# A change to a kernel

A Trainium2 kernel in raw Bass. Each change is traced through the code before it is run; then its result is given, and at the end why.

## The inputs

From the reference program:

~~~python
kernel_name = 'mk_prb_d1_jaxref_r8_ddfff2'
_drawn_inputs = setup_inputs
def setup_inputs(seed: int=0):
    np.random.seed(seed)
    _w = jnp.asarray
    def _L0_attn_setup():
        import jax, jax.numpy as jnp
        import numpy as np
        D_MODEL = 128
        N_HEADS = 16
        HEAD_DIM = D_MODEL // N_HEADS
        ROPE_BASE = 10000.0
        def _rope(q, k):
            S, Dh = (q.shape[1], q.shape[-1])
            inv_freq = 1.0 / ROPE_BASE ** (jnp.arange(0, Dh, 2, dtype=jnp.float32) / Dh)
            t = jnp.arange(S, dtype=jnp.float32)
            freqs = jnp.outer(t, inv_freq)
            emb = jnp.concatenate([freqs, freqs], axis=-1)
            cos = jnp.cos(emb)[None, :, None, :]
            sin = jnp.sin(emb)[None, :, None, :]
            def rotate_half(v):
                v1, v2 = (v[..., :Dh // 2], v[..., Dh // 2:])
                return jnp.concatenate([-v2, v1], axis=-1)
            return (q * cos + rotate_half(q) * sin, k * cos + rotate_half(k) * sin)
        key = jax.random.key(seed)
        ks = jax.random.split(key, 5)
        B, S = (1, 512)
        scale = 1.0 / np.sqrt(D_MODEL)
        x = jax.random.normal(ks[0], (B, S, D_MODEL), dtype=jnp.float32)
        Wq = jax.random.normal(ks[1], (D_MODEL, D_MODEL), dtype=jnp.float32) * scale
        Wk = jax.random.normal(ks[2], (D_MODEL, D_MODEL), dtype=jnp.float32) * scale
        Wv = jax.random.normal(ks[3], (D_MODEL, D_MODEL), dtype=jnp.float32) * scale
        Wo = jax.random.normal(ks[4], (D_MODEL, D_MODEL), dtype=jnp.float32) * scale
        return {'x': x, 'Wq': Wq, 'Wk': Wk, 'Wv': Wv, 'Wo': Wo}
    _L0_attn_in = _L0_attn_setup()
    def _L0_ffn_setup():
        import jax, jax.numpy as jnp
        import numpy as np
        B, N, C, F, E, K = (2, 256, 128, 512, 8, 2)
        key = jax.random.key(seed)
        k = jax.random.split(key, 6)
        xavier1 = float(np.sqrt(6.0 / (C + F)))
        xavier2 = float(np.sqrt(6.0 / (F + C)))
        return {'x': jax.random.normal(k[0], (B, N, C), dtype=jnp.float32), 'router_w': jax.random.normal(k[1], (E, C), dtype=jnp.float32) * 0.01, 'w1': jax.random.uniform(k[2], (E, F, C), dtype=jnp.float32, minval=-xavier1, maxval=xavier1), 'b1': jnp.zeros((E, F), dtype=jnp.float32), 'w2': jax.random.uniform(k[3], (E, C, F), dtype=jnp.float32, minval=-xavier2, maxval=xavier2), 'b2': jnp.zeros((E, C), dtype=jnp.float32)}
    _L0_ffn_in = _L0_ffn_setup()
    _d = {'L0_attn_x': _L0_attn_in['x'], 'L0_attn_Wq': _L0_attn_in['Wq'], 'L0_attn_Wk': _L0_attn_in['Wk'], 'L0_attn_Wv': _L0_attn_in['Wv'], 'L0_attn_Wo': _L0_attn_in['Wo'], 'L0_ffn_router_w': _L0_ffn_in['router_w'], 'L0_ffn_w1': _L0_ffn_in['w1'], 'L0_ffn_b1': _L0_ffn_in['b1'], 'L0_ffn_w2': _L0_ffn_in['w2'], 'L0_ffn_b2': _L0_ffn_in['b2']}
    _x0 = _d['L0_attn_x']
    _d['L0_attn_x'] = jax.random.normal(jax.random.fold_in(jax.random.key(seed), 1), (4, 1024, 128), dtype=_x0.dtype)
    del _x0
    return _d
def setup_inputs(seed=0):
    import zlib
    import numpy as np
    out = dict(_drawn_inputs(seed))
    spreads = {'L0_ffn_b1': (0.0, 0.1), 'L0_ffn_b2': (0.0, 0.1)}
    factors = {}
    for name, (base, spread) in spreads.items():
        noise = np.random.default_rng([zlib.crc32(name.encode()), seed]).standard_normal(out[name].shape)
        drawn = base * np.exp(spread * noise) if base else spread * noise
        out[name] = jnp.asarray(drawn.astype(out[name].dtype))
    for name, factor in factors.items():
        out[name] = (out[name] * factor).astype(out[name].dtype)
    return out
~~~

## The kernel

This version passes the check below. Parts that the changes do not touch are left out, as marked.

~~~python
from contextlib import ExitStack
import concourse.bass as bass
from concourse import mybir
F32 = mybir.dt.float32
BF16 = mybir.dt.bfloat16
F32R = mybir.dt.float32r
I32 = mybir.dt.int32
ACT = mybir.ActivationFunctionType
ALU = mybir.AluOpType
AX_X = mybir.AxisListType.X
P = 128
B, S, C = 4, 1024, 128
T = S // P
NT = B * T
H, DH = 16, 8
HG = 4
G = H // HG
UNITS = B * G
E, F = 8, 512
FC = F // P
HALF = 512
CK = HALF // P
PARTS = 2
KROWS = PARTS * PARTS * DH
KALL = KROWS + 2
HALF_P = P // 2
PAIRS = HG // 2
# ... lines 28 to 30 left out
SLOTS = 2 * B * S
ROUND = P
TILES = SLOTS // P + E
WIDE = F + FC + F
GOT = 8
LAST = UNITS - G
class Steps:
    def __init__(self, eng, sem, base=0):
        self.eng, self.sem, self.base, self.n = eng, sem, base, 0
    def done(self, ins):
        ins.then_inc(self.sem, 1)
        self.n += 1
    def settle(self):
        self.eng.wait_ge(self.sem, self.base + self.n)
def past(n):
    return not (isinstance(n, int) and n == 0)
# ... lines 47 to 68 left out
def more_sequences(b):
    return not isinstance(b, int) or b + 1 < B
# ... lines 71 to 74 left out
def piece_width(qb, c):
    return min((qb + 1) * P - c * HALF, HALF)
# ... lines 77 to 86 left out
def block_program(nc, x, w_projs, router, w_experts, b2, rope_t, consts, masks, out,
                  parts_d, zero_rows_d, heads_d, slots_in_d, slots_out_d, sums_d):
    ctx = ExitStack()
    with ctx:
        def sb(name, shape, dt=F32):
            return ctx.enter_context(nc.sbuf_tensor(name, shape, dt))
        def psum(name, shape):
            return ctx.enter_context(nc.psum_tensor(name, shape, F32))
        def sem(name):
            return ctx.enter_context(nc.semaphore(name))
        ITEMS, STEPS = max_items(), attention_steps()
        NI, NS = len(ITEMS), len(STEPS)
# ... lines 99 to 114 stand in the diff
        cos_s, sin_s = tabs[:, 0, :], tabs[:, 1, :]
        b2_blk = tabs[:].rearrange("p a (t c) -> p (a t) c", c=C)
        w_proj = sb("w_proj", [P, 7, C])
        w_router = sb("w_router", [P, E])
        v_all = sb("v_all", [P, UNITS, T, HG * DH])
        logits = sb("logits", [P, NT, E])
        rt = [staged[:, 0, i * NT * E:(i + 1) * NT * E].rearrange(
# ... lines 122 to 125 left out
        gates = logits
# ... lines 127 to 132 left out
        NMASK = 3 * P + HALF_P
        NCONST = 3 * P + E + NT * E + TILES
        const_s = sb("const_s", [P, NCONST])
        ident = const_s[:, 0:P]
# ... lines 137 to 140 left out
        masks_b = sb("masks_b", [P, NMASK], BF16)
        pick_b = [masks_b[:, i * P:(i + 1) * P] for i in range(2)]
        hide_b = [masks_b[:, 2 * P:3 * P], masks_b[:, 3 * P:3 * P + HALF_P]]
        before_b = sb("before_b", [P, P], BF16)
        ones_b = sb("ones_b", [P, P], BF16)
        chosen_b = rt2[3].bitcast(BF16)[:, 0:NT * E]
        eps_s = sb("eps_s", [P, 1])
        table_s = sb("table_s", [P, 2])
        stacks = [sb(f"stack{i}", [P, 2, PAIRS, S], F32R) for i in range(4)]
# ... lines 150 to 164 stand in the diff
        w_s = [staged[:, i, :] for i in range(2)]
        hid = [q_high[:][:, i * F:(i + 1) * F] for i in range(2)]
        yst = [k_high[:][:, i * C:(i + 1) * C] for i in range(4)]
        got = [k_high[:][:, (4 + i) * C:(5 + i) * C] for i in range(GOT)]
# ... lines 169 to 171 left out
        over_last, heads_last = probs[0][:, 0, :], probs[0][:, 1, :]
        bank = ctx.enter_context(nc.psum_tensor("bank", [P, 8, HALF], F32))
        pair = [bank[:, 2 * i:2 * i + 2, :].rearrange("p a b -> p (a b)") for i in range(4)]
        st = [bank[:, i, :] for i in range(3)]
# ... lines 176 to 184 stand in the diff
        scoresT_made probs_made diag_seen diag_masked probs_used v_staged heads_copied """
        names += """experts_loaded w1_free w1_staged w2_free w2_staged xT_made xT_ready
        h_made hid_low hid_high y_made y_copied
# ... lines 188 to 194 stand in the diff
        y_stored = [sem(f"y_stored{i}") for i in range(4)]
        gathered = [sem(f"gathered{i}") for i in range(GOT)]
        late_loaded = [sem(f"late_loaded{i}") for i in range(B)]
        mrow_stored = [sem(f"mrow_stored{i}") for i in range(2)]
        stack_loaded = [sem(f"stack_loaded{i}") for i in range(4)]
        last_loaded = [sem(f"last_loaded{c}") for c in range(2)]
        heads_stored = [sem(f"heads_stored{i}") for i in range(2)]
# ... lines 202 to 209 left out
        assert AT_START + sum(TILES_OF_STEP_0[:TURN]) == NI
        plan_0 = [[(1, AT_START + sum(TILES_OF_STEP_0[:j]) + i) for i in range(n)] if j < TURN else plan[j]
# ... lines 212 to 217 stand in the diff
        INVERTS = {4: 0, 5: 1, 7: 2}
        TRANSFERS = [[1, 0, 0, 11, 2, 1, 0, 2]] * 2 + [[1, 0, 0, 12, 2, 1, 0, 2]] + [[1, 0, 0, 9, 2, 0, 0, 0]]
# ... lines 220 to 230 left out
        def _(sp):
            def load_x(b):
                sp.dma_start(x_all[:, b * T:(b + 1) * T, :],
                             x[b * S:(b + 1) * S, :].rearrange("(t p) c -> p t c", p=P)).then_inc(x_loaded[b], 16)
            load_x(0)
            sp.dma_start(const_s[:], consts).then_inc(s["const_loaded"], 16)
            sp.dma_start(masks_s, masks).then_inc(s["masks_loaded"], 16)
            sp.dma_start(w_proj[:], w_projs).then_inc(s["w_loaded"], 16)
            sp.dma_start(w_router[:], router).then_inc(s["w_loaded"], 16)
            load_x(1)
            for n in range(2):
                sp.dma_start(tabs[:, n, :], rope_t[n:n + 1, :, :].broadcast_to([H, DH, S])
# ... lines 243 to 262 stand in the diff
                        "o (h g) a d s -> g (o a d) h s", g=2)[g]
                    sp.dma_start((qstk, kstk)[n][r][g][at * DH:(at + count) * DH, :, :].bitcast(F32), src
                                 ).then_inc(stack_loaded[r], 16)
                for g in range(2):
                    rows(1, g, 0, 0, 2)
                    rows(0, g, 0, 0, 2)
                    rows(0, g, 2, 0, 2)
                    rows(1, g, 2, 1, 1)
                    rows(1, g, 3, 0, 1)
                    sp.dma_start(qstk[r][g][KROWS:KALL, :, :].bitcast(F32).rearrange("n h s -> n (h s)"), zero_rows_d
                                 ).then_inc(stack_loaded[r], 16)
# ... lines 274 to 366 left out
            def store_tile(j, r):
                sp.wait_ge(s["y_copied"], j + 1)
                sp.dma_start(slots_out_d[bass.ds(j * P, P), :], yst[r]).then_inc(y_stored[r], 16)
# ... lines 370 to 377 left out
                for j in range(4):
                    load_tile(j, j)
# ... lines 380 to 405 stand in the diff
            for c in range(2):
                store_last(c)
            sp.wait_ge(s["out_stored"], 16 * (B + 1))
        @block.gpsimd
# ... lines 410 to 447 stand in the diff
            def scatter(n):
                k2, t = divmod(n, NT)
                pool.indirect_dma_start(out=slots_in_d, out_offset=bass.IndirectOffsetOnAxis(
# ... lines 451 to 463 left out
            def unit(u, r):
                for n, (c, kb, q0) in enumerate(STEPS):
                    if kb >= 4 * c:
# ... lines 467 to 477 left out
                        if isinstance(u, int):
                            for i in share_of(TRANSFERS, r, d):
                                scatter(i) if u < G else gather(i)
            def before_last():
                for r in range(4):
# ... lines 483 to 541 stand in the diff
                    if n >= 3 or past(u):
                        act.wait_ge(s["probs_used"], u * NS + n - 2)
# ... lines 544 to 548 left out
            def tile_T(j, r):
                act.wait_ge(s["xT_made"], j + 1)
                nc.scalar.copy(xtT[r % 2], ms[r % 2][:, 2 * P:3 * P]).then_inc(s["xT_ready"], 1)
# ... lines 552 to 571 left out
            def experts():
                act.wait_ge(s["experts_loaded"], 16)
# ... lines 574 to 580 stand in the diff
            unit(LAST, 0, LEAD)
            experts()
# ... lines 583 to 586 left out
        def _(dve):
            v = nc.vector
            def row_stats(b):
                dve.wait_ge(x_loaded[b], 16)
                for t in range(b * T, (b + 1) * T):
                    last = v.bn_stats(halves[:, t, :], x_all[:, t, :])
                last.then_inc(s["ln_halves"], 1)
                dve.wait_ge(s["ln_halves"], b + 1)
                for t in range(b * T, (b + 1) * T):
# ... lines 596 to 641 stand in the diff
            def step(ins):
                k.done(ins)
                k.settle()
            em = em8.unsqueeze(1).broadcast_to([P, NT, E])
            m0, m1, one1, one2 = rt
            dve.wait_ge(s["logits_copied"], B)
            dve.wait_ge(s["const_loaded"], 16)
            dve.wait_ge(s["xn_ready"], B)
            step(v.reduce_max(r_s[:, 0, :], logits[:], AX_X))
            v.tensor_tensor(m0, logits[:], wide(r_s[:, 0, :]), ALU.subtract).then_inc(s["rt_shifted"], 1)
            dve.wait_ge(s["rt_exped"], 1)
# ... lines 653 to 664 left out
            v.tensor_tensor(chosen_b, one1.rearrange(flat), one2.rearrange(flat), ALU.add
                            ).then_inc(s["chosen_ready"], 1)
            step(v.scalar_tensor_tensor(r_s[:, 0, :], share[:, 0, :], 1e-9, share[:, 1, :], ALU.add, ALU.add))
            step(v.reciprocal(r_s[:, 1, :], r_s[:, 0, :]))
            step(v.tensor_tensor(share[:], share[:], r_s[:, 1, :].unsqueeze(1).broadcast_to([P, 2, NT]), ALU.mult))
            step(v.tensor_tensor(gates[:], one1, wide(share[:, 0, :]), ALU.mult))
# ... lines 671 to 685 stand in the diff
                v.tensor_tensor(m[:, :, 1, :], m[:, :, 1, :], m[:, :, 2, :], ALU.min).then_inc(s["max_joined"], 1)
                dve.wait_ge(s["max_joined"], u + 1)
                least = m[:, :, 0:2, :].rearrange("p (h g) a t -> p g h (a t)", g=2)
                neg = mneg[r % 2][:, 0:2 * HG * T].rearrange("p (g n h t) -> p n g h t", g=2, n=2, h=PAIRS)
                for g in range(2):
                    last = v.tensor_copy(neg[:, 0, g, :, :].bitcast(F32R), least[:, g, :, :])
                last.then_inc(s["mneg_ready"], 1)
                dve.wait_ge(s["mneg_ready"], 2 * u + 1)
                for g in range(2):
                    last = v.tensor_tensor(neg[:, 1, g, :, :].bitcast(F32R), least[:, g, :, :], neg[:, 0, g, :, :],
                                           ALU.subtract)
                last.then_inc(s["mneg_ready"], 1)
# ... lines 698 to 703 stand in the diff
                v.tensor_copy(mrow[r % 2][:], src).then_inc(s["scores_read"], 1)
# ... lines 705 to 752 left out
                v.tensor_tensor(a, ms[(UNITS * MI + b) % 2], a, ALU.add).then_inc(s["scores_read"], 1)
# ... lines 754 to 782 left out
            def experts():
                dve.wait_ge(s["experts_loaded"], 16)
# ... lines 785 to 791 stand in the diff
            total, upto, place, _ = rt2
            et = "p (e t) -> p e t"
            earlier = bank[:, 0, 0:NT * E].rearrange("p (t e) -> p t e", e=E)
            inblock = bank[:, 0, NT * E:2 * NT * E].rearrange("p (t e) -> p e t", e=E)
            dve.wait_ge(s["counted"], 1)
# ... lines 797 to 816 left out
            dve.wait_ge(s["v_made"], B)
            step(v.tensor_tensor(below, r_e[:, 1, :].unsqueeze(1).broadcast_to([P, TILES, E]),
                                 starts.unsqueeze(2).broadcast_to([P, TILES, E]), ALU.is_le))
# ... lines 820 to 826 stand in the diff
            all_units(dve, unit, None, experts)
# ... lines 828 to 835 left out
            v.tensor_tensor(heads_last, oraw[1], over_last, ALU.mult).then_inc(s["att_ready"], 1)
            for c in range(2):
                dve.wait_ge(s["proj_made"], B + c)
                dve.wait_ge(s["combined"], 2 * NT)
                t0 = (B - 1) * T + c * CK
                a = acc[:, t0:t0 + CK, :].rearrange("p t c -> p (t c)")
                at = ms[(UNITS * MI + B - 1) % 2][:, c * HALF:(c + 1) * HALF]
                v.tensor_tensor(a, at, a, ALU.add).then_inc(s["scores_read"], 1)
# ... lines 844 to 891 stand in the diff
                if not (isinstance(u, int) and u * MI + n < 2):
                    pe.wait_ge(s["scores_read"], u * MI + n - 1)
                for i, (qb, c, _) in enumerate(subs):
                    w = piece_width(qb, c)
                    diagonal = qb // CK == c
                    for g in range(2):
                        col = g * HALF + i * w
                        last = mm(at[:, col:col + w], qstk[r][g][:, hp, qb * P:(qb + 1) * P],
                                  kstk[r][g][:, hp, c * HALF:c * HALF + w], start=True, stop=not diagonal)
                    if diagonal:
                        for k in range(2):
                            for g in range(2):
                                col = g * HALF + i * w + w - P + k * HALF_P
                                rows = slice(g * HALF_P, (g + 1) * HALF_P)
                                last = mm(at[:, col:col + P - k * HALF_P], pick_b[k][rows, :], hide_b[k][rows, :],
                                          start=False, stop=k == 1)
                last.then_inc(s["scores_made"], 1)
# ... lines 909 to 922 left out
            def products(u, r, n):
# ... lines 924 to 931 left out
                for h in range(HG):
                    last = mm(pv[32 * h:32 * h + 32, q0:HALF], vst[r % 2][:, kb, h, :], probs[n % 3][:, h, q0:HALF],
                              start=kb == 0, stop=kb == 4 * c + 3)
                last.then_inc(s["probs_used"], 1)
            def unit(u, r):
                for j in range(NS):
# ... lines 938 to 953 left out
                    if isinstance(u, int) and (u, j) in PROJECTS:
                        project(PROJECTS[u, j])
            LOADS = 2 * 6
# ... lines 957 to 963 stand in the diff
                pe.wait_ge(s["w1_staged"], j + 1)
                for f in range(FC):
                    col = f * P if f < 2 else HALF + (f - 2) * P
                    last = mm(at[:, col:col + P], w_s[r % 2][:, f * P:(f + 1) * P], xtT[r % 2],
                              start=True, stop=True)
                    if f % 2:
                        last.then_inc(s["h_made"], 1)
            def turn_tile(j, r):
# ... lines 972 to 974 left out
                nc.tensor.transpose(ms[r % 2][:, 2 * P:3 * P], xt[r % 4], ident).then_inc(s["xT_made"], 1)
            def results(j, r):
# ... lines 977 to 981 left out
                for f in range(FC):
                    last = mm(pv[:, 0:C], hid[r % 2][:, f * P:(f + 1) * P],
# ... lines 984 to 1002 left out
            def project(b):
                at = ms[(UNITS * MI + b) % 2]
                pe.wait_ge(s["att_ready"], b + 1)
                pe.wait_ge(s["scores_read"], UNITS * MI + b - 1)
                pe.wait_ge(s["b2_loaded"], 16 * (NT // 2))
                for c in range(2):
                    ps = at[:, c * HALF:(c + 1) * HALF]
                    bias_rows(ps, b, c)
                    for t in range(CK):
                        col = (c * CK + t) * P
# ... lines 1013 to 1031 stand in the diff
                for h in range(HG):
                    score(0, 0, n, h)
# ... lines 1034 to 1036 left out
            mm(st[0], sum_rows, oraw[1], start=True, stop=True).then_inc(s["sums_spread"], 1)
            at = ms[(UNITS * MI + B - 1) % 2]
            pe.wait_ge(s["scores_read"], UNITS * MI + B - 2)
            for c, n in ((0, H), (1, H - HG)):
                pe.wait_ge(s["att_ready"], B + c)
                ps = at[:, c * HALF:(c + 1) * HALF]
                bias_rows(ps, B - 1, c)
                for t in range(CK):
                    col = (c * CK + t) * P
                    last = mm(ps[:, t * C:(t + 1) * C], heads_s[B - 1][0:n * DH, col:col + P],
# ... lines 1047 to 1050 left out
            for t in range(CK):
                last = mm(ps[:, t * C:(t + 1) * C], heads_last[:, t * P:(t + 1) * P], w_proj[:, 6, :],
# ... lines 1053 to 1071 left out
        np.eye(P), np.triu(np.ones((P, P)), k=1),
# ... lines 1073 to 1096 left out
    args.append(nc.dram_tensor("parts_d", (2, UNITS, HG, PARTS, DH, S), F32, kind="Internal").ap())
    args.append(nc.dram_tensor("zero_rows_d", (2, PAIRS * S), F32, kind="Internal").ap())
    args.append(nc.dram_tensor("heads_d", (UNITS, HG, DH + 1, S), F32, kind="Internal").ap())
    args.append(nc.dram_tensor("slots_in_d", (TILES * P, C), F32, kind="Internal").ap())
# ... lines 1101 to 1105 left out
~~~

## The check

Each version is built for the chip and then run in the instruction-level simulator with its race detector on. The run must end, and the outputs must be finite and agree with the reference within bounds. A version can fail by a data race, a semaphore race, a deadlock, NaN or inf, wrong values, a read of memory that it has not written, or a refusal by the build. The simulator fills memory that was never written with NaN and refuses most reads of bytes that still belong to an earlier tile.

## Change 1, to the kernel above

~~~diff
--- before.py
+++ after.py
@@ -99,16 +99,15 @@
         MI = NI + 1
         early = sb("early", [P, E * WIDE])
         x_all = early[:, 0:NT * C].rearrange("p (t c) -> p t c", c=C)
-        tq, tk, qr, kr = (early[:, NT * C + i * S:NT * C + (i + 1) * S] for i in range(4))
         xn_all = sb("xn_all", [P, NT, C])
         acc = xn_all
         tiles_s = sb("tiles_s", [P, T, C])
-        xn = tiles_s[:]
         staged = sb("staged", [P, 2, WIDE])
         halves = staged[:, 1, 0:6 * NT].rearrange("p (t n) -> p t n", n=6)
         mean_var = staged[:, 1, 6 * NT:8 * NT].rearrange("p (t n) -> p t n", n=2)
         std, rstd = (staged[:, 1, i * NT:(i + 1) * NT] for i in (8, 9))
         xnT = sb("xnT", [P, S])
+        xnTs = [xnT[:], tiles_s[:].rearrange("p t c -> p (t c)")]
         q_high = sb("q_high", [P, S])
         k_high = sb("k_high", [P, 3 * HALF])
         tabs = sb("tabs", [P, 2, S])
@@ -150,15 +149,19 @@
         qstk = [[t[g * HALF_P:(g + 1) * HALF_P, 0, :, :] for g in range(2)] for t in stacks]
         kstk = [[t[g * HALF_P:(g + 1) * HALF_P, 1, :, :] for g in range(2)] for t in stacks]
         probs = [sb(f"probs{i}", [P, HG, HALF]) for i in range(3)]
-        masks_s = probs[0][:].rearrange("p h q -> p (h q)")[:, 0:NMASK]
-        ones_rows = probs[1][0:2, :, :].rearrange("n h q -> n (h q)")
-        zero_rows = probs[2][0:2, :, :].rearrange("n h q -> n (h q)")
-        zeros = probs[2][:, 0, 0:C]
+        spare = [t[:].rearrange("p h q -> p (h q)") for t in probs]
+        masks_s = spare[0][:, 0:NMASK]
+        zeros = const_s[:, P:2 * P]
+        turned_q, turned_k, rope_q, rope_k = (
+            [early[:, NT * C + i * S:NT * C + (i + 1) * S], spare[i // 2][:, i % 2 * S:(i % 2 + 1) * S]]
+            for i in range(4))
+        high_q, high_k = [q_high[:], spare[2][:, 0:S]], [k_high[:, 0:S], spare[2][:, S:2 * S]]
         vst = [sb(f"vst{i}", [P, T, HG, 32]) for i in range(2)]
         oraw = [xnT[:, i * HALF:(i + 1) * HALF] for i in range(2)]
         mx = [sb(f"mx{i}", [P, HG, 3, CK]) for i in range(2)]
         mneg = [sb(f"mneg{i}", [P, P]) for i in range(2)]
         mrow = [sb(f"mrow{i}", [2 * HG * T, P]) for i in range(2)]
+        zero_rows, one_rows = (mrow[i][0:2, :].unsqueeze(1).broadcast_to([2, PAIRS * T, P]) for i in range(2))
         gT = tiles_s[:, 6:8, :]
         xt = [tiles_s[:, i, :] for i in range(4)]
         xtT = [tiles_s[:, 4 + i, :] for i in range(2)]
@@ -176,9 +179,9 @@
         pv = bank[:, 3, :]
         ms = [pair[2], pair[3]]
         names = """const_loaded w_loaded tab_loaded eps_ready table_loaded consts_ready pool_step
-        ln_halves ln_stats ln_std ln_rstd xn_ready xn_kept xnT_made xnT_ready
-        q_made qs_made k_made ks_made q_used qs_used k_used ks_used roped
-        q_first k_first q_split k_split stack_cleared ones_loaded zeros_stored masks_loaded v_made v_copied logits_made logits_copied """
+        ln_halves ln_stats ln_std ln_rstd xn_ready xnT_made xnT_ready
+        q_made qs_made k_made ks_made q_used qs_used k_used ks_used roped ones_ready rows_zero rows_ready
+        q_first k_first q_split k_split stack_cleared zeros_stored masks_loaded v_made v_copied logits_made logits_copied """
         names += """rt_step rt_shifted rt_exped chosen_ready counted gT_made routed
         zeros_ready slots_zeroed scattered """
         names += """scores_made scores_read mneg_ready max_joined
@@ -188,7 +191,7 @@
         acc_loaded b2_zeroed b2_loaded combined sums_loaded sums_inverted att_ready sums_spread over_made
         proj_made out_stored"""
         s = {n: sem(n) for n in names.split()}
-        parts_written = [sem(f"{n}_parts_written") for n in "qk"]
+        parts_written = [[sem(f"{n}_parts_written{i}") for i in range(2)] for n in "qk"]
         x_loaded = [sem(f"x_loaded{b}") for b in range(B)]
         sums_stored = [sem(f"sums_stored{b}") for b in range(B)]
         xt_loaded = [sem(f"xt_loaded{i}") for i in range(4)]
@@ -212,6 +215,15 @@
                   for j, n in enumerate(TILES_OF_STEP_0)]
         def plan_of(u, j):
             return (plan_0 if isinstance(u, int) and u == 0 else plan)[j]
+        PREPARED = {(2, "k"): 1, (2, "ks"): 1, (2, "v"): 1, (3, "logits"): 1, (3, "q"): 1, (3, "qs"): 1, (3, "k"): 1,
+                    (3, "ks"): 1, (3, "v"): 1}
+        def items_at(b, stage):
+            keys = list(PREPARED)
+            if (b, stage) not in PREPARED:
+                return range(0)
+            first = sum(PREPARED[k] for k in keys[:keys.index((b, stage))])
+            return range(first, first + PREPARED[b, stage])
+        WARM = [28, 30, 1, 6, 16]
         HALFWAY = (LAST + 1) * MI + sum(ahead == 2 for step in plan for ahead, _ in step)
         PROJECTS = {(LAST + 3, 2): 0, (LAST + 3, 5): 1, (LAST + 3, 8): 2}
         FINISHES = {(LAST + 2, 11): 0, (LAST + 3, 2): 1, (LAST + 3, 5): 2}
@@ -243,20 +255,21 @@
                              ).then_inc(s["tab_loaded"], 16)
             for b in range(2, B):
                 load_x(b)
-            def keep_rows(b):
-                sp.wait_ge(s["xn_ready"], b + 1)
-                sp.dma_start(xn_all[:, b * T:(b + 1) * T, :], xn).then_inc(s["xn_kept"], 16)
             def keep_parts(b):
-                for n, (ready, tiles) in enumerate(((s["q_split"], (q_high[:], qr)), (s["k_split"], (k_high[:, 0:S], kr)))):
-                    sp.wait_ge(ready, b + 1)
-                    for a in range(PARTS):
-                        sp.dma_start(parts_d[n, b * G:(b + 1) * G, :, a, :, :].rearrange("g h d s -> (g h) d s"),
-                                     tiles[a]).then_inc(parts_written[n], 16)
-            def load_ones():
-                for t in kstk:
-                    for g in range(2):
-                        sp.dma_start(t[g][KROWS:KALL, :, :].bitcast(F32).rearrange("n h s -> n (h s)"), ones_rows
-                                     ).then_inc(s["ones_loaded"], 16)
+                for first, n, part, tile in (("q_first", 0, 0, high_q[b % 2]), ("k_first", 1, 0, high_k[b % 2]),
+                                             ("q_split", 0, 1, rope_q[b % 2]), ("k_split", 1, 1, rope_k[b % 2])):
+                    sp.wait_ge(s[first], b + 1)
+                    sp.dma_start(parts_d[n, b * G:(b + 1) * G, :, part, :, :].rearrange("g h d s -> (g h) d s"), tile
+                                 ).then_inc(parts_written[n][b % 2], 16)
+            def load_ones(i):
+                sp.wait_ge(s["stack_cleared"], i + 1)
+                for g in range(2):
+                    sp.dma_start(kstk[i][g][KROWS:KALL, :, :].bitcast(F32).rearrange("n h (t q) -> n (h t) q", q=P), one_rows
+                                 ).then_inc(stack_loaded[i], 16)
+            def zero_slots(i):
+                tiles = slice(i * TILES // 4, (i + 1) * TILES // 4)
+                sp.dma_start(slots_in_d.rearrange("(j p) c -> p j c", p=P)[:, tiles, :],
+                             zeros.unsqueeze(1).broadcast_to([P, TILES // 4, C])).then_inc(s["slots_zeroed"], 16)
             def load_stacks(u, r):
                 def rows(n, g, at, part, count):
                     src = parts_d[n, bass.ds(u, 1), :, part:part + count, :, :].rearrange(
@@ -380,26 +393,25 @@
             def experts():
                 all_tiles(sp, tile)
                 store_tile(TILES - 1, (TILES - 1) % 4)
-            keep_rows(0)
+            sp.wait_ge(s["rows_ready"], 1)
+            sp.dma_start(zero_rows_d.rearrange("n (t q) -> n t q", q=P), zero_rows).then_inc(s["zeros_stored"], 16)
             for b in range(B):
-                if more_sequences(b):
-                    keep_rows(b + 1)
                 keep_parts(b)
-                if b == 1:
-                    sp.wait_ge(s["consts_ready"], 1)
-                    sp.wait_ge(s["stack_cleared"], len(stacks))
-                    load_ones()
-                    sp.dma_start(zero_rows_d, zero_rows).then_inc(s["zeros_stored"], 16)
+                if b == 0:
+                    for written in parts_written:
+                        sp.wait_ge(written[0], 16 * PARTS)
+                if b == 0:
                     sp.wait_ge(s["zeros_stored"], 16)
-                    for written in parts_written:
-                        sp.wait_ge(written, 16 * PARTS)
-                if b:
-                    load_stacks(b - 1, b - 1)
-            sp.wait_ge(s["zeros_ready"], 1)
-            sp.dma_start(slots_in_d.rearrange("(j p) c -> p j c", p=P),
-                         zeros.unsqueeze(1).broadcast_to([P, TILES, C])).then_inc(s["slots_zeroed"], 16)
+                if b < 3:
+                    load_ones(b)
+                    load_stacks(b, b)
+                if b == 0:
+                    sp.wait_ge(s["zeros_ready"], 1)
+                zero_slots(b)
+            load_ones(3)
             for written in parts_written:
-                sp.wait_ge(written, 16 * PARTS * B)
+                for i in range(2):
+                    sp.wait_ge(written[i], 16 * PARTS * 2)
             store_max_rows(0, 0)
             all_units(sp, unit, before_tiles, experts)
             store_out(B - 2)
@@ -410,38 +422,39 @@
         def _(pool):
             k = Steps(pool, s["pool_step"])
             pool.memset(eps_s[:], EPS).then_inc(s["eps_ready"], 1)
-            pool.memset(probs[2][:], 0.0).then_inc(s["zeros_ready"], 1)
-            pool.wait_ge(s["zeros_ready"], 1)
+            pool.memset(ones_b[:], 1.0).then_inc(s["ones_ready"], 1)
             def split(b):
-                for n, (used, used2, t, r, first, split_done, high) in enumerate((
-                        ("q_used", "qs_used", tq, qr, "q_first", "q_split", q_high[:]),
-                        ("k_used", "ks_used", tk, kr, "k_first", "k_split", k_high[:, 0:S]))):
+                i = b % 2
+                for n, (used, used2, t, r) in enumerate((("q_used", "qs_used", turned_q[i], rope_q[i]),
+                                                         ("k_used", "ks_used", turned_k[i], rope_k[i]))):
                     pool.wait_ge(s[used], b + 1)
                     pool.wait_ge(s[used2], b + 1)
                     pool.tensor_tensor(r, r, t, ALU.add).then_inc(s["roped"], 1)
-                    pool.wait_ge(s["roped"], 2 * b + n + 1)
+                for first, r, high, split_done in (("q_first", rope_q[i], high_q[i], "q_split"),
+                                                   ("k_first", rope_k[i], high_k[i], "k_split")):
+                    pool.wait_ge(s["roped"], 2 * b + 2)
                     pool.wait_ge(s[first], b + 1)
                     pool.tensor_tensor(r.bitcast(F32R), r, high, ALU.subtract).then_inc(s[split_done], 1)
-            pool.wait_ge(s["const_loaded"], 16)
-            pool.wait_ge(s["masks_loaded"], 16)
-            k.done(pool.tensor_copy(masks_b[:], masks_s))
-            k.settle()
-            k.done(pool.tensor_copy(before_b[:], const_s[:, P:2 * P]))
-            k.settle()
-            k.done(pool.memset(ones_b[:], 1.0))
-            k.settle()
-            k.done(pool.memset(ones_rows, 1.0))
-            k.settle()
+            pool.memset(mrow[0][:], 0.0).then_inc(s["rows_zero"], 1)
+            pool.wait_ge(s["rows_zero"], 1)
+            pool.memset(mrow[1][:], 1.0).then_inc(s["rows_ready"], 1)
             for i in range(2):
                 k.done(pool.memset(mneg[i][:], 0.0))
                 k.settle()
-            pool.sem_inc(s["consts_ready"], 1)
             for i in range(2):
                 k.done(pool.memset(vst[i][:], 0.0))
                 k.settle()
                 k.done(pool.memset(vst[i][:, :, :, DH:DH + 1], 1.0))
                 k.settle()
-            with pool.Fori(0, B) as b:
+            pool.wait_ge(s["const_loaded"], 16)
+            k.done(pool.tensor_copy(before_b[:], const_s[:, P:2 * P]))
+            k.settle()
+            pool.memset(zeros, 0.0).then_inc(s["zeros_ready"], 1)
+            pool.wait_ge(s["masks_loaded"], 16)
+            k.done(pool.tensor_copy(masks_b[:], masks_s))
+            k.settle()
+            pool.sem_inc(s["consts_ready"], 1)
+            for b in range(B):
                 split(b)
             pool.wait_ge(s["k_split"], B)
             pool.memset(b2_blk, 0.0).then_inc(s["b2_zeroed"], 1)
@@ -483,59 +496,61 @@
                     pool.wait_ge(y_stored[r], 16 * TILES // 4)
             pool.wait_ge(s["v_copied"], B)
             stage_v(0, 0)
-            pool.wait_ge(s["slots_zeroed"], 16)
+            pool.wait_ge(s["slots_zeroed"], 16 * 4)
             pool.wait_ge(s["routed"], 1)
-            pool.wait_ge(s["xn_kept"], 16 * B)
+            pool.wait_ge(s["xn_ready"], B)
             all_units(pool, unit, None, before_last)
         @block.scalar
         def _(act):
-            def roots(begin, end):
-                act.wait_ge(s["ln_stats"], end)
-                t = slice(begin * T, end * T)
+            def roots(b):
+                act.wait_ge(s["ln_stats"], b + 1)
+                t = slice(b * T, (b + 1) * T)
                 nc.scalar.activation(std[:, t], mean_var[:, t, 1], ACT.Sqrt, bias=eps_s[:]).then_inc(s["ln_std"], 1)
             def turned(b):
                 act.wait_ge(s["xnT_made"], b + 1)
-                if past(b):
-                    act.wait_ge(s["v_made"], b)
-                nc.scalar.copy(xnT[:], pair[0]).then_inc(s["xnT_ready"], 1)
-            def sequence(b):
+                if b >= 2:
+                    act.wait_ge(s["v_made"], b - 1)
+                nc.scalar.copy(xnTs[b % 2], pair[0]).then_inc(s["xnT_ready"], 1)
+            def keep_logits(b):
                 act.wait_ge(s["logits_made"], b + 1)
-                nc.scalar.copy(logits[:, bass.ds(b * T, T), :],
-                               pair[2][:, 0:T * E].rearrange("p (t e) -> p t e", e=E)).then_inc(s["logits_copied"], 1)
+                nc.scalar.copy(logits[:, b * T:(b + 1) * T, :],
+                               pair[0][:, 0:T * E].rearrange("p (t e) -> p t e", e=E)).then_inc(s["logits_copied"], 1)
+            def keep_values(b):
                 act.wait_ge(s["v_made"], b + 1)
-                nc.scalar.copy(v_all[:, bass.ds(b * G, G), :, :].rearrange("p g t e -> p t g e"),
+                nc.scalar.copy(v_all[:, b * G:(b + 1) * G, :, :].rearrange("p g t e -> p t g e"),
                                pair[1].rearrange("p (t g e) -> p t g e", t=T, g=G)).then_inc(s["v_copied"], 1)
-                if more_sequences(b):
-                    turned(b + 1)
-                else:
-                    act.wait_ge(s["rt_shifted"], 1)
-                    nc.scalar.activation(rt[1], rt[0], ACT.Exp).then_inc(s["rt_exped"], 1)
-                if past(b):
-                    act.wait_ge(parts_written[0], 16 * PARTS * b)
-                act.wait_ge(s["roped"], 2 * b + 1)
-                nc.scalar.copy(q_high[:].bitcast(F32R), qr).then_inc(s["q_first"], 1)
-                if past(b):
-                    act.wait_ge(parts_written[1], 16 * PARTS * b)
-                act.wait_ge(s["roped"], 2 * b + 2)
-                nc.scalar.copy(k_high[:, 0:S].bitcast(F32R), kr).then_inc(s["k_first"], 1)
+            def high(b, n):
+                tile, r, first = ((high_q, rope_q, "q_first"), (high_k, rope_k, "k_first"))[n]
+                if b >= 2:
+                    act.wait_ge(parts_written[n][b % 2], 16 * PARTS)
+                act.wait_ge(s["roped"], 2 * b + n + 1)
+                nc.scalar.copy(tile[b % 2].bitcast(F32R), r[b % 2]).then_inc(s[first], 1)
             def clear_stack(i):
                 nc.scalar.copy(stacks[i][:].rearrange("p a h s -> p (a h s)"),
                                zeros[:, 0:1].broadcast_to([P, 2 * PAIRS * S])).then_inc(s["stack_cleared"], 1)
             act.wait_ge(s["eps_ready"], 1)
             nc.scalar.activation(table_s[:, 0:1], eps_s[:], ACT.Sqrt).then_inc(s["table_loaded"], 1)
-            roots(0, 1)
-            roots(1, 2)
+            roots(0)
+            roots(1)
+            turned(0)
+            keep_logits(0)
+            roots(2)
             act.wait_ge(s["zeros_ready"], 1)
             clear_stack(0)
-            turned(0)
-            roots(2, B)
-            for i in range(1, len(stacks)):
-                clear_stack(i)
-            nc.scalar.activation(table_s[:, 1:2], eps_s[:], ACT.Exp).then_inc(s["table_loaded"], 1)
-            sequence(0)
-            with act.Fori(1, B - 1) as b:
-                sequence(b)
-            sequence(B - 1)
+            for b in range(B):
+                high(b, 0)
+                keep_values(b)
+                if b + 1 < B:
+                    turned(b + 1)
+                if b == 0:
+                    roots(3)
+                    nc.scalar.activation(table_s[:, 1:2], eps_s[:], ACT.Exp).then_inc(s["table_loaded"], 1)
+                high(b, 1)
+                if b + 1 < B:
+                    keep_logits(b + 1)
+                    clear_stack(b + 1)
+            act.wait_ge(s["rt_shifted"], 1)
+            nc.scalar.activation(rt[1], rt[0], ACT.Exp).then_inc(s["rt_exped"], 1)
             def unit(u, begin=0, end=NS):
                 for n in range(begin, end):
                     c, kb, q0 = STEPS[n]
@@ -574,7 +589,8 @@
                 stage_w1(0, 0)
                 tile_T(0, 0)
                 all_tiles(act, tile)
-            act.wait_ge(s["slots_zeroed"], 16)
+            for written in parts_written:
+                act.wait_ge(written[1], 16 * PARTS * 2)
             unit(0)
             with act.Fori(1, LAST) as u:
                 unit(u)
@@ -596,46 +612,69 @@
                     last = v.bn_aggr(mean_var[:, t, :], halves[:, t, :])
                 last.then_inc(s["ln_stats"], 1)
             def normalise(b):
-                dve.wait_ge(s["ln_std"], b + 1 if isinstance(b, int) and b == 0 else 3)
-                cols = bass.ds(b * T, T)
+                dve.wait_ge(s["ln_std"], b + 1)
+                cols = slice(b * T, (b + 1) * T)
                 v.reciprocal(rstd[:, cols], std[:, cols]).then_inc(s["ln_rstd"], 1)
                 dve.wait_ge(s["ln_rstd"], b + 1)
-                if past(b):
-                    dve.wait_ge(s["xnT_made"], b)
-                    dve.wait_ge(s["xn_kept"], 16 * b)
-                for t in range(T):
-                    col = bass.ds(b * T + t, 1)
-                    last = v.tensor_scalar(xn[:, t, :],
-                                           x_all[:, col, :].rearrange("p o c -> p (o c)"),
-                                           mean_var[:, col, 0], rstd[:, col], ALU.subtract, ALU.mult)
+                for t in range(b * T, (b + 1) * T):
+                    last = v.tensor_scalar(xn_all[:, t, :], x_all[:, t, :], mean_var[:, t, 0:1], rstd[:, t:t + 1],
+                                           ALU.subtract, ALU.mult)
                 last.then_inc(s["xn_ready"], 1)
             def cosine(b, made, used, ps, t, n):
                 dve.wait_ge(s[made], b + 1)
-                if past(b):
-                    dve.wait_ge(s["roped"], 2 * b + n - 2)
-                v.tensor_tensor(t, ps, cos_s, ALU.mult).then_inc(s[used], 1)
+                if b >= 2:
+                    dve.wait_ge(s["roped"], 2 * (b - 2) + n)
+                v.tensor_tensor(t[b % 2], ps, cos_s, ALU.mult).then_inc(s[used], 1)
             def sine(b, made, used, written, ps, r):
                 dve.wait_ge(s[made], b + 1)
-                if past(b):
-                    dve.wait_ge(written, 16 * PARTS * b)
-                v.tensor_tensor(r, ps, sin_s, ALU.mult).then_inc(s[used], 1)
-            def sequence(b):
-                cosine(b, "q_made", "q_used", pair[1], tq, 1)
-                if more_sequences(b):
-                    normalise(b + 1)
-                sine(b, "qs_made", "qs_used", parts_written[0], pair[2], qr)
-                cosine(b, "k_made", "k_used", pair[3], tk, 2)
-                sine(b, "ks_made", "ks_used", parts_written[1], pair[0], kr)
+                if b >= 2:
+                    dve.wait_ge(written[b % 2], 16 * PARTS)
+                v.tensor_tensor(r[b % 2], ps, sin_s, ALU.mult).then_inc(s[used], 1)
+            def cos_q(b):
+                cosine(b, "q_made", "q_used", pair[1], turned_q, 1)
+            def sin_q(b):
+                sine(b, "qs_made", "qs_used", parts_written[0], pair[0], rope_q)
+            def cos_k(b):
+                cosine(b, "k_made", "k_used", pair[1], turned_k, 2)
+            def sin_k(b):
+                sine(b, "ks_made", "ks_used", parts_written[1], pair[0], rope_k)
+            def read_item(u, r, n):
+                hp, subs = ITEMS[n]
+                qb, c, a = subs[0]
+                w = piece_width(qb, c)
+                dve.wait_ge(s["scores_made"], u * MI + n + 1)
+                src = ms[(r * MI + n) % 2].rearrange("p (g k) -> p g k", g=2)[:, :, 0:len(subs) * w]
+                to = mx[r % 2][:, 2 * hp:2 * hp + 2, a:a + len(subs), qb % CK]
+                v.tensor_reduce(to, src.rearrange("p g (a k) -> p g a k", k=w), AX_X, ALU.max, negate=True
+                                ).then_inc(s["scores_read"], 1)
+            def early_items(b, stage):
+                for n in items_at(b, stage):
+                    read_item(0, 0, n)
             row_stats(0)
             normalise(0)
             row_stats(1)
+            normalise(1)
+            dve.wait_ge(s["tab_loaded"], 16 * 2)
+            cos_q(0)
             row_stats(2)
+            sin_q(0)
+            normalise(2)
+            cos_k(0)
             row_stats(3)
-            dve.wait_ge(s["tab_loaded"], 16 * 2)
-            sequence(0)
-            with dve.Fori(1, B - 1) as b:
-                sequence(b)
-            sequence(B - 1)
+            sin_k(0)
+            for b in range(1, B):
+                early_items(b, "logits")
+                cos_q(b)
+                early_items(b, "q")
+                sin_q(b)
+                early_items(b, "qs")
+                if b == 1:
+                    normalise(3)
+                cos_k(b)
+                early_items(b, "k")
+                sin_k(b)
+                early_items(b, "ks")
+                early_items(b, "v")
             k = Steps(dve, s["rt_step"])
             def wide(t):
                 return t.unsqueeze(2).broadcast_to([P, NT, E])
@@ -671,15 +710,6 @@
             step(v.tensor_tensor(m1, one2, wide(share[:, 1, :]), ALU.mult))
             v.tensor_tensor(gates[:], gates[:], m1, ALU.add).then_inc(s["chosen_ready"], 1)
             dve.wait_ge(s["consts_ready"], 1)
-            def read_item(u, r, n):
-                hp, subs = ITEMS[n]
-                qb, c, a = subs[0]
-                w = piece_width(qb, c)
-                dve.wait_ge(s["scores_made"], u * MI + n + 1)
-                src = ms[(r * MI + n) % 2].rearrange("p (g k) -> p g k", g=2)[:, :, 0:len(subs) * w]
-                to = mx[r % 2][:, 2 * hp:2 * hp + 2, a:a + len(subs), qb % CK]
-                v.tensor_reduce(to, src.rearrange("p g (a k) -> p g a k", k=w), AX_X, ALU.max, negate=True
-                                ).then_inc(s["scores_read"], 1)
             def split_max(u, r):
                 dve.wait_ge(s["scores_read"], u * MI + NI)
                 m = mx[r % 2]
@@ -698,6 +728,11 @@
             def copy_rows(u, r):
                 dve.wait_ge(s["scores_made"], u * MI + MI)
                 dve.wait_ge(s["mneg_ready"], 2 * u + 2)
+                if isinstance(u, int) and u == 0:
+                    dve.wait_ge(s["zeros_stored"], 16)
+                if isinstance(u, int) and u == 1:
+                    for i in range(4):
+                        dve.wait_ge(stack_loaded[i], 32 + 12 * 16)
                 if not isinstance(u, int) or u >= 2:
                     dve.wait_ge(mrow_stored[r % 2], 32 * u if r % 2 == 0 else 32 * (u - 1))
                 src = ms[(r * MI + NI) % 2][0:2 * HG * T, 0:P]
@@ -785,7 +820,7 @@
                 stage_w2(0, 0, expert_of(0))
                 all_tiles(dve, tile)
                 copy_y(TILES - 1, (TILES - 1) % 4)
-            for n in range(NI):
+            for n in range(sum(PREPARED.values()), NI):
                 read_item(0, 0, n)
             split_max(0, 0)
             copy_rows(0, 0)
@@ -820,7 +855,6 @@
             step(v.reduce_sum(ends, below, AX_X))
             step(v.tensor_scalar(expert[:], ends, float(E - 1), None, ALU.min))
             dve.wait_ge(s["gT_made"], 1)
-            dve.wait_ge(s["xn_kept"], 16 * B)
             v.tensor_copy(gT.rearrange("p a b -> p (a b)"), bank[:, 1, 0:2 * P]).then_inc(s["routed"], 1)
             for n in range(AT_START):
                 read_item(1, 1, n)
@@ -844,48 +878,66 @@
         @block.tensor
         def _(pe):
             mm = nc.tensor.matmul
-            pe.wait_ge(s["const_loaded"], 16)
-            pe.wait_ge(s["w_loaded"], 16 * 2)
-            def sequence(b):
+            def keep_warm(n, to):
+                for _ in range(n):
+                    mm(bank[:, to, :], ones_b[:], ones_b[:].unsqueeze(1).broadcast_to([P, CK, P]), start=True, stop=True)
+            def turn_rows(b):
                 pe.wait_ge(s["xn_ready"], b + 1)
-                if past(b):
+                if b:
                     pe.wait_ge(s["ks_used"], b)
                 for t in range(T):
-                    last = nc.tensor.transpose(pair[0][:, t * P:(t + 1) * P], xn[:, t, :], ident)
+                    last = nc.tensor.transpose(pair[0][:, t * P:(t + 1) * P], xn_all[:, b * T + t, :], ident)
                 last.then_inc(s["xnT_made"], 1)
+            def project_rows(b, w, ps, made):
+                for c in range(2):
+                    last = mm(pair[ps][:, c * HALF:(c + 1) * HALF], w_proj[:, w, :],
+                              xnTs[b % 2][:, c * HALF:(c + 1) * HALF], start=True, stop=True)
+                last.then_inc(s[made], 1)
+            def early_items(b, stage):
+                for n in items_at(b, stage):
+                    if n == 0:
+                        pe.wait_ge(stack_loaded[0], stack_count(0, 0))
+                        pe.wait_ge(s["consts_ready"], 1)
+                    score_item(0, 0, n)
+            def sequence(b):
                 pe.wait_ge(s["xnT_ready"], b + 1)
-                for w, ps, made, free in ((0, 1, "q_made", "v_copied"), (1, 2, "qs_made", "logits_copied"),
-                                          (2, 3, "k_made", "k_used"), (3, 0, "ks_made", None)):
-                    if free and past(b):
-                        pe.wait_ge(s[free], b)
-                    for c in range(2):
-                        last = mm(pair[ps][:, c * HALF:(c + 1) * HALF], w_proj[:, w, :],
-                                  xnT[:, c * HALF:(c + 1) * HALF], start=True, stop=True)
-                    last.then_inc(s[made], 1)
-                pe.wait_ge(s["qs_used"], b + 1)
                 for t in range(T):
-                    last = mm(pair[2][:, t * E:(t + 1) * E], xnT[:, t * P:(t + 1) * P], w_router[:],
+                    last = mm(pair[0][:, t * E:(t + 1) * E], xnTs[b % 2][:, t * P:(t + 1) * P], w_router[:],
                               start=True, stop=True)
                 last.then_inc(s["logits_made"], 1)
+                early_items(b, "logits")
+                if b:
+                    pe.wait_ge(s["v_copied"], b)
+                project_rows(b, 0, 1, "q_made")
+                early_items(b, "q")
+                pe.wait_ge(s["logits_copied"], b + 1)
+                project_rows(b, 1, 0, "qs_made")
+                early_items(b, "qs")
                 pe.wait_ge(s["q_used"], b + 1)
+                project_rows(b, 2, 1, "k_made")
+                early_items(b, "k")
+                pe.wait_ge(s["qs_used"], b + 1)
+                project_rows(b, 3, 0, "ks_made")
+                early_items(b, "ks")
+                pe.wait_ge(s["k_used"], b + 1)
                 for t in range(T):
-                    last = mm(pair[1][:, t * C:(t + 1) * C], xnT[:, t * P:(t + 1) * P], w_proj[:, 4, :],
+                    last = mm(pair[1][:, t * C:(t + 1) * C], xnTs[b % 2][:, t * P:(t + 1) * P], w_proj[:, 4, :],
                               start=True, stop=True)
                 last.then_inc(s["v_made"], 1)
-            sequence(0)
-            with pe.Fori(1, B) as b:
-                sequence(b)
-            pe.wait_ge(s["ks_used"], B)
-            pe.wait_ge(s["consts_ready"], 1)
-            pe.wait_ge(s["chosen_ready"], 1)
-            mm(bank[:, 0, 0:NT * E], before_b[:], chosen_b, start=True, stop=True)
-            mm(bank[:, 0, NT * E:2 * NT * E], ones_b[:], chosen_b, start=True, stop=True).then_inc(s["counted"], 1)
-            pe.wait_ge(s["chosen_ready"], 2)
-            for a in range(2):
-                last = nc.tensor.transpose(bank[:, 1, a * P:(a + 1) * P],
-                                           gates[:, a * NT // 2:(a + 1) * NT // 2, :].rearrange("p t e -> p (t e)"),
-                                           ident)
-            last.then_inc(s["gT_made"], 1)
+                early_items(b, "v")
+                if b + 1 < B:
+                    turn_rows(b + 1)
+            def count_tokens():
+                pe.wait_ge(s["ks_used"], B)
+                pe.wait_ge(s["chosen_ready"], 1)
+                mm(bank[:, 0, 0:NT * E], before_b[:], chosen_b, start=True, stop=True)
+                mm(bank[:, 0, NT * E:2 * NT * E], ones_b[:], chosen_b, start=True, stop=True).then_inc(s["counted"], 1)
+                pe.wait_ge(s["chosen_ready"], 2)
+                for a in range(2):
+                    last = nc.tensor.transpose(bank[:, 1, a * P:(a + 1) * P],
+                                               gates[:, a * NT // 2:(a + 1) * NT // 2, :].rearrange("p t e -> p (t e)"),
+                                               ident)
+                last.then_inc(s["gT_made"], 1)
             def score_item(u, r, n):
                 hp, subs = ITEMS[n]
                 at = ms[(r * MI + n) % 2]
@@ -957,7 +1009,7 @@
             def mrow_count(u, r):
                 return 32 * (u + 2 - r % 2)
             def stack_count(u, r):
-                return (16 * LOADS // 4) * (u - r + 4)
+                return (16 * LOADS // 4) * (u - r + 4) + 32
             def hidden(j, r):
                 at = ms[r % 2]
                 pe.wait_ge(s["xT_ready"], j + 1)
@@ -1013,19 +1065,25 @@
                         last = mm(ps[:, t * C:(t + 1) * C], heads_s[b][:, col:col + P],
                                   w_proj[:, 5, :], start=False, stop=t == CK - 1)
                 last.then_inc(s["proj_made"], 1)
+            pe.wait_ge(s["ones_ready"], 1)
+            keep_warm(WARM[0], 0)
+            pe.wait_ge(s["const_loaded"], 16)
+            pe.wait_ge(s["w_loaded"], 16 * 2)
+            turn_rows(0)
+            for b in range(B):
+                sequence(b)
             pe.wait_ge(s["v_copied"], B)
-            pe.wait_ge(s["logits_copied"], B)
-            pe.wait_ge(s["k_used"], B)
-            pe.wait_ge(s["ks_used"], B)
-            pe.wait_ge(s["consts_ready"], 1)
-            pe.wait_ge(s["ones_loaded"], 16 * 8)
-            pe.wait_ge(stack_loaded[0], stack_count(0, 0))
-            for n in range(NI):
+            keep_warm(WARM[1], 3)
+            count_tokens()
+            for n in range(sum(PREPARED.values()), NI):
                 score_item(0, 0, n)
+                keep_warm(WARM[2], 3)
+            keep_warm(WARM[3], 3)
             turn_max(0, 0)
             pe.wait_ge(stack_loaded[1], stack_count(1, 1))
             for n in range(AT_START):
                 score_item(1, 1, n)
+            keep_warm(WARM[4], 3)
             pe.wait_ge(mrow_stored[0], mrow_count(0, 0))
             pe.wait_ge(s["routed"], 1)
             for n in range(LEAD):
~~~

### Trace

1. The hunks in order.
 - Buffers: `tq, tk, qr, kr` are replaced by pairs, index 0 in `early` (or `q_high`, `k_high`) and index 1 in `spare` (probs). `xn` is gone, `xnTs` adds `tiles_s`, `zeros` moves to `const_s[:, P:2 * P]`, and the zero and one rows come from `mrow`.
 - Semaphores: `xn_kept` and `ones_loaded` go; `ones_ready`, `rows_zero`, `rows_ready` come; `parts_written` becomes 2x2.
 - Schedule: `PREPARED` holds nine early items; `WARM` holds filler counts.
 - SP: `keep_parts`, `load_ones(i)`, `zero_slots(i)` and a new order.
 - Pool: new constant order, unrolled `split`.
 - Act: unrolled loop, `high`, spread `clear_stack`.
 - DVE: direct writes to `xn_all`, early `read_item`, new waits in `copy_rows`, one wait dropped before `gT`.
 - PE: only pairs 0 and 1 in the prologue, early items in pairs 2 and 3, `keep_warm`, `count_tokens`, and `+ 32` in `stack_count`.

2. Shapes. `mrow[i][0:2, :]` broadcasts to [2, 16, 128]; `zero_rows_d` as "n t q" is [2, 16, 128]; the stack rows "n (h t) q" are also [2, 16, 128], with h stride 1024 = 8 * 128. `TILES` = 64 + 8 = 72, so each quarter has 18 tiles. `tiles_s` flattens to 1024 = S. The last slice in `early` ends at 4096 + 2048, or less than before. No new large SBUF allocation appears. `keep_warm` writes 512 fp32 columns, one bank.

3. Does `cos_q(1)` overwrite `masks_s` before Pool converts it? `turned_q[1]` is `spare[0][:, 0:1024]` and `masks_s` is its first 448 columns. For b = 1, `cosine` waits only `q_made` 2. PE reaches that after `xnT_ready` 2. Act runs `turned(1)` after `high(0, 0)`, which waits `roped` 1, and Pool raises `roped` only after the settled masks copy. The chain orders them. `turned_k[1]` uses columns 1024 on.

4. Are the two parities reused safely? At b = 2, `sin_q` waits `parts_written[0][0]` >= 32. Sequence 0 contributes exactly two DMAs, 32. Sequence 2's DMAs need `q_first` 3, hence `roped` 5, hence this very sine, so they cannot fill the count. Both copies imply `q_split` finished, which covers Pool's reads of `rope_q[0]` and `high_q[0]`. `cos_q(2)` waits `roped` 1, `cos_k(2)` waits `roped` 2: the additions that read the old turned tiles. At b = 3 the same holds with parity 1.

5. `xnTs`: `turned(2)` waits `v_made` 1 and `turned(3)` waits `v_made` 2, the last readers of each. `gT` in `tiles_s[:, 6:8]` is written after `gT_made`, behind all PE projections; the dropped `xn_kept` wait guarded a DMA that no longer exists. Scatters read `xn_all` after `xn_ready` B.

6. PSUM. Pair 0 carries transpose, logits, qs, ks: logits follow `xnT_ready`, qs follows `logits_copied` b+1, ks follows `qs_used` b+1, the next transpose follows `ks_used` b+1. Pair 1 carries q, k, v: guarded by `v_copied` b, `q_used`, `k_used`. Warm matmuls hit bank 0 before anything else uses it, and bank 3 only after `v_copied` B. Could the early ones collide with the Act reader? No: nothing else has used bank 0 yet, and before those on bank 3 Act's last value copy has completed. The Trainium skill describes PE matmuls as completing in program order, so PE's own rewrites of these banks are ordered.

7. Early items. PE order from b = 2: k, item 0, ks, item 1, v, item 2; b = 3: logits, item 3, q, item 4, qs, item 5, k, item 6, ks, item 7, v, item 8. DVE reads 0 after `cos_k(2)`, 1 and 2 after `sin_k(2)`, 3 before `cos_q(3)`, 4 after it, and so on. PE item 3 waits `scores_read` 2, items 0 and 1; item 6 waits 5, item 4. Each is readable without a later PE instruction. Item 0 also waits the stack and `consts_ready`, which covers the masks and later `before_b`. Both final loops begin at 9.

8. Act and DVE cycle? `normalise(2)` needs `ln_std` 3; Act issues `roots(2)` after `keep_logits(0)`, which needs only sequence 0's transpose. `roots(3)` follows `turned(1)`, needing `ks_used` 1 from `sin_k(0)`, and DVE runs `row_stats(3)` before it. `normalise(3)` sits after `sin_q(1)`; `qs_made` 2 needs `logits_copied` 2, supplied after `high(0, 1)` with `roped` 2. It advances. For b = 2, `high(2, 0)` waits SP's sequence 0 stores; SP reaches them with nothing from b = 2.

9. Stacks. `load_ones(i)` adds 32 and `load_stacks` 12 * 16 = 192, total 224. `stack_count(0, 0)` = 48 * 4 + 32 = 224, matching. `load_ones(i)` waits `stack_cleared` i+1; Act clears stack 0 before its loop and b+1 at the end of iterations 0 to 2. SP's loads for u = 0, 1, 2 all belong to sequence 0, whose parts are awaited at b = 0, as is `zeros_stored`.

10. Source rows. `rows_ready` follows Pool's wait on `rows_zero`, so both `mrow` tiles are filled. `copy_rows(0, 0)` waits `zeros_stored`. `copy_rows(1, 1)` waits 224 on all four stacks, covering every read of `mrow[1]`. Does this hang on stack 3? Its 192 come from `load_stacks(3, 3)` in SP's unit lines, which are left out; stack 3 has no earlier reader there, so a load placed before the unit-1 row store is enough. The printed lines show no cycle.

11. `zeros` overwrites the triangle in `const_s` after the settled `before_b` copy; PE's `ident` is columns 0 to 127, disjoint. `slots_zeroed` reaches 4 * 16 = 64, the value Pool awaits. Act's new wait of 64 on each `written[1]` covers both odd sequences' DMA reads of probs before unit 0 overwrites it. SP awaits both parities before its later work.

12. Removed PE waits: `k_used` and `ks_used` are met in `sequence(3)` and `count_tokens`, `logits_copied` 4 before qs of b = 3. `score_item` and `stack_count` are defined before the moved `sequence` calls. `count_tokens` waits only on DVE's `ks_used` and routing, which precede DVE's item 9.

13. Weighing: no failure follows from the printed lines. The riskiest new access is the sequence 1 rotary tile over `masks_s`, closed by `act.wait_ge(s["roped"], 2 * b + n + 1)` ahead of `turned(1)`. The remaining doubt is the stack 3 wait against left-out SP lines. The forecast is a pass.

Verdict before the run: it passes the check (chance of passing: 80 in 100).

### Result

The version passed the check. It also gave the right result on a Trainium2 chip.

## Why change 1 passed

A near version failed with a semaphore race:

~~~text
SemaphoreRace: DVE (I-3411) waits for semaphore $218 stack_loaded3 >= 32, which can be met by SP (I-150) (incremented it to 16), SP (I-151) (incremented it to 32) and also by SP (I-171) (incremented it to 208), SP (I-172) (incremented it to 224): on hardware the wait may pass after either.
~~~

From that version to this one:

~~~diff
--- before.py
+++ after.py
@@ -733,5 +733,5 @@
                 if isinstance(u, int) and u == 1:
                     for i in range(4):
-                        dve.wait_ge(stack_loaded[i], 32 if i == 3 else 32 + 12 * 16)
+                        dve.wait_ge(stack_loaded[i], 32 + 12 * 16)
                 if not isinstance(u, int) or u >= 2:
                     dve.wait_ge(mrow_stored[r % 2], 32 * u if r % 2 == 0 else 32 * (u - 1))
~~~

The place that could most easily break is `mrow[1]`. `one_rows` makes its first two rows the source of `load_ones(i)`, and DVE's `copy_rows(1, 1)` later overwrites that tile. The two DMAs of `load_ones(3)` raise `stack_loaded[3]` by 16 each. The twelve DMAs of `load_stacks` raise the same semaphore to 32 + 12 * 16 = 224.

The near version waited only for 32 on `stack_loaded[3]`. Its message names I-150 and I-151, which raise it to 16 and 32, and I-171 and I-172, which raise it to 208 and 224. By SP's order and the counts, the first two are the DMAs of `load_ones(3)` and the last two are the last of the twelve stack loads. SP waits on `parts_written` in between, but nothing printed makes it wait for `stack_loaded[3]` between the two groups, and the message shows that the stack loads are not ordered after DVE's wait either, so 32 does not show that the reads of `mrow[1]` ended.

The Trainium skill's DMA page says the same: DMAs complete out of order, and two in flight on one semaphore can fill each other's count.

`dve.wait_ge(stack_loaded[i], 32 + 12 * 16)` asks for everything the fourteen DMAs give, so none can be missing. The rule comes from the message and that page. PE's `stack_count` also adds 32, which gives 224 for the first use. This version passed the simulator and gave the right result on the chip; the near version's chip behaviour was not run.

The trace in hindsight. The forecast was right. Step 10 decided it: it names the wait for 224 and the reads of `mrow[1]` behind it, and step 9 counts 32 + 192. Neither asks whether a smaller count could be met by other increments, which is what the near version broke, and step 13 ranks another access as riskiest.

Step 2 is false in "ends at 4096 + 2048, or less than before": `rope_k[0]` ends at 4096 + 4 * 1024 = 8192, the same as before, inside 8 * 1028 = 8224. Step 10 rested on left-out SP lines for stack 3; the pass settles that this wait does not hang.

To carry over. When a change puts a second group of DMAs on a semaphore that already counts others in flight, check that each wait asks for the full total of all of them, or that the increments it does not count are ordered after the wait or after the increments it counts. Check above all a wait that frees the source tile of the first group.
